# A change to a kernel

A Trainium2 kernel in raw Bass. Each change is traced through the code before it is run; then its result is given, and at the end why.

## The inputs

The reference program's inputs, by name, type and shape:

~~~text
L0_attn_X: float32 [4, 1024, 128]
L0_attn_Wq: float32 [128, 1024]
L0_attn_Wk: float32 [128, 1024]
L0_attn_Wv: float32 [128, 1024]
L0_attn_Wpost: float32 [1024, 128]
L0_ffn_router_w: float32 [8, 128]
L0_ffn_w1: float32 [8, 128, 256]
L0_ffn_w2: float32 [8, 256, 128]
L0_c: float32 [4, 128]
L0_wmod: float32 [128, 768]
L1_attn_Wq: float32 [128, 128]
L1_attn_Wk: float32 [128, 128]
L1_attn_Wv: float32 [128, 128]
L1_attn_Wo: float32 [128, 128]
L1_ffn_gate_w: float32 [8, 128]
L1_ffn_w1: float32 [8, 128, 128]
L1_ffn_b1: float32 [8, 128]
L1_ffn_w2: float32 [8, 128, 128]
L1_ffn_b2: float32 [8, 128]
L1_ffn_w3: float32 [8, 128, 128]
L1_ffn_b3: float32 [8, 128]
L1_ffn_sw1: float32 [256, 128]
L1_ffn_sw2: float32 [256, 128]
L1_ffn_sw3: float32 [128, 256]
L1_c: float32 [4, 128]
L1_wmod: float32 [128, 768]
L2_attn_wq: float32 [128, 32]
L2_attn_bq: float32 [32]
L2_attn_wqc: float32 [32, 0]
L2_attn_bqc: float32 [0]
L2_attn_wqr: float32 [128, 128]
L2_attn_bqr: float32 [128]
L2_attn_wkv: float32 [128, 32]
L2_attn_bkv: float32 [32]
L2_attn_wkr: float32 [128, 128]
L2_attn_bkr: float32 [128]
L2_attn_wkc: float32 [32, 0]
L2_attn_bkc: float32 [0]
L2_attn_wv: float32 [32, 128]
L2_attn_bv: float32 [128]
L2_attn_wo: float32 [128, 128]
L2_attn_bo: float32 [128]
L2_ffn_ln_gamma: float32 [128]
L2_ffn_ln_beta: float32 [128]
L2_ffn_abel_w: float32 [128, 128]
L2_ffn_abel_b: float32 [128]
L2_ffn_moe_gate_w: float32 [128, 8]
L2_ffn_moe_gate_b: float32 [8]
L2_ffn_ew1: float32 [8, 128, 256]
L2_ffn_eb1: float32 [8, 256]
L2_ffn_ew2: float32 [8, 256, 128]
L2_ffn_eb2: float32 [8, 128]
L2_ffn_gens: float32 [3, 128, 128]
L2_ffn_gc_w: float32 [256, 1]
L2_ffn_gc_b: float32 [1]
L2_c: float32 [4, 128]
L2_wmod: float32 [128, 768]
L3_attn_Wq_w: float32 [128, 128]
L3_attn_Wq_b: float32 [128]
L3_attn_Wk_w: float32 [128, 128]
L3_attn_Wk_b: float32 [128]
L3_attn_Wv_w: float32 [128, 128]
L3_attn_Wv_b: float32 [128]
L3_attn_Wo_w: float32 [128, 128]
L3_attn_Wo_b: float32 [128]
L3_attn_Ww_w: float32 [16, 128]
L3_attn_Ww_b: float32 [16]
L3_attn_Wr_w: float32 [16, 128]
L3_attn_Wr_b: float32 [16]
L3_ffn_gate_w: float32 [8, 128]
L3_ffn_gate_b: float32 [8]
L3_ffn_w1: float32 [8, 512, 128]
L3_ffn_b1: float32 [8, 512]
L3_ffn_w2: float32 [8, 128, 512]
L3_ffn_b2: float32 [8, 128]
L3_c: float32 [4, 128]
L3_wmod: float32 [128, 768]
~~~

## The kernel

This version passes the check below. Parts that the changes do not touch are left out, as marked.

~~~python
from contextlib import ExitStack
import concourse.bass as bass
from concourse import mybir
F32 = mybir.dt.float32
F32R = mybir.dt.float32r
BF16 = mybir.dt.bfloat16
I32 = mybir.dt.int32
U32 = mybir.dt.uint32
ALU = mybir.AluOpType
ACT = mybir.ActivationFunctionType
AX = mybir.AxisListType.X
P = 128
BATCH = 4
SEQ = 1024
TILES = SEQ // P
# ... lines 16 to 22 left out
SHIFT_A, SCALE_A, GATE_A, SHIFT_B, SCALE_B, GATE_B = range(6)
# ... lines 24 to 27 left out
def load_and_modulation(nc, t, sem, d):
# ... lines 29 to 33 left out
    with ExitStack() as ctx:
# ... lines 35 to 41 left out
        scales = t.MOD[:, :, SCALE_A:SCALE_B + 1:3, :]
        with nc.Block() as block:
            @block.sync
            def _(sp):
                sp.dma_start(cT[:], d["c_T"]).then_inc(s_c, 16)
                for l in range(LAYERS):
                    sp.dma_start(wmod[:, l, :], d[f"L{l}_wmod"]).then_inc(s_c, 16)
                for b in range(BATCH):
                    sp.dma_start(t.X[:, b * TILES:(b + 1) * TILES, :],
                                 d["L0_attn_X"][b].rearrange("(i p) f -> p i f", p=P)).then_inc(s_once, 16)
                sp.dma_start(t.ident[:], d["ident"]).then_inc(s_once, 16)
                sp.wait_ge(s_once, 16 * (BATCH + 1))
            @block.scalar
            def _(act):
                act.wait_ge(s_c, 16 * (1 + LAYERS))
                act.activation(cs[:], cT[:], ACT.Silu).then_inc(s_silu, 1)
            @block.tensor
            def _(pe):
                pe.wait_ge(s_c, 16 * (1 + LAYERS))
                pe.wait_ge(s_silu, 1)
                for l in range(LAYERS):
                    for j in range(6):
                        mm = pe.matmul(mod_ps[:, (l * 6 + j) * BATCH:(l * 6 + j + 1) * BATCH],
                                       wmod[:, l, j * P:(j + 1) * P], cs[:, l * BATCH:(l + 1) * BATCH],
                                       start=True, stop=True)
                mm.then_inc(s_mm, 1)
            @block.vector
            def _(dve):
                dve.wait_ge(s_mm, 1)
                dve.tensor_copy(t.MOD[:], mod_ps.rearrange("p (l j b) -> p l j b", l=LAYERS, j=6)).then_inc(s_v, 1)
                dve.wait_ge(s_v, 1)
                dve.tensor_scalar(scales, scales, 1.0, None, ALU.add).then_inc(s_v, 1)
                dve.tensor_scalar(sign[:], gates, 0.0, 2.0, ALU.is_ge, ALU.mult).then_inc(s_v, 1)
                dve.scalar_tensor_tensor(size[:], gates, -1.0, gates, ALU.mult, ALU.max).then_inc(s_v, 1)
                dve.wait_ge(s_v, 4)
                dve.tensor_scalar(sign[:], sign[:], -1.0, None, ALU.add).then_inc(s_v, 1)
# ... lines 78 to 84 stand in the diff
    s_add = sem(f"{name}_res_added")
    s_st, s_mv = sem(f"{name}_ln_statistics"), sem(f"{name}_ln_mean_variance")
    s_var, s_v = sem(f"{name}_ln_variance"), sem(f"{name}_ln_vector_steps")
    s_sd = sem(f"{name}_ln_deviation")
    s_xn = sem(f"{name}_ln_normalised")
    s_tr = sem(f"{name}_ln_transposed")
    s_ht = sem(f"{name}_ln_modulated")
    half = TILES // 2
    STEPS = 6
    with ExitStack() as ctx:
        xn = t.YT[:].rearrange("p (i f) -> p i f", f=P)
        st = ctx.enter_context(nc.sbuf_tensor(f"{name}_st", [P, NT, 6], F32))
        mv = ctx.enter_context(nc.sbuf_tensor(f"{name}_mv", [P, NT, 2], F32))
        sc = ctx.enter_context(nc.sbuf_tensor(f"{name}_sc", [P, 5, NT], F32))
        VAR, SD, RS, SQR, TMP = range(5)
        with nc.Block() as block:
            if load is not None:
# ... lines 102 to 107 stand in the diff
                    if add:
                        for c in (2 * b, 2 * b + 1):
                            dve.wait_ge(s_yt, c + 1)
                            x = t.X[:, c * half:(c + 1) * half, :]
                            dve.tensor_tensor(x, t.PS[:, c % 4, :].rearrange("p (i f) -> p i f", f=P), x,
                                              ALU.add).then_inc(s_add, 1)
                        dve.wait_ge(s_add, 2 * b + 2)
                    for i in range(b * TILES, (b + 1) * TILES):
                        dve.bn_stats(st[:, i, :], t.X[:, i, :]).then_inc(s_st, 1)
                def mean_variance(b):
                    dve.wait_ge(s_st, (b + 1) * TILES)
                    for i in range(b * TILES, (b + 1) * TILES):
                        dve.bn_aggr(mv[:, i, :], st[:, i, :]).then_inc(s_mv, 1)
                    dve.wait_ge(s_mv, (b + 1) * TILES)
                    tl = slice(b * TILES, (b + 1) * TILES)
                    dve.tensor_scalar(sc[:, VAR, tl], mv[:, tl, 1], EPS, None, ALU.add).then_inc(s_var, 1)
                def normalise(b):
                    tl = slice(b * TILES, (b + 1) * TILES)
# ... lines 126 to 138 left out
                    for i in range(b * TILES, (b + 1) * TILES):
                        dve.tensor_scalar(xn[:, i, :], t.X[:, i, :], sc[:, SQR, i:i + 1], sc[:, RS, i:i + 1],
# ... lines 141 to 148 left out
            def _(act):
                def modulate(b):
                    for c in (2 * b, 2 * b + 1):
                        act.wait_ge(s_tr, c + 1)
                        act.activation(t.HT[:, c * CH:(c + 1) * CH], t.PS[:, 4 + c % 4, :], ACT.Identity,
                                       bias=t.MOD[:, layer, shift, b:b + 1],
                                       scale=t.MOD[:, layer, scale, b:b + 1]).then_inc(s_ht, 1)
                for b in range(BATCH):
                    act.wait_ge(s_var, b + 1)
                    tl = slice(b * TILES, (b + 1) * TILES)
                    act.activation(sc[:, SD, tl], sc[:, VAR, tl], ACT.Sqrt).then_inc(s_sd, 1)
                    if b > 1:
                        modulate(b - 2)
                modulate(BATCH - 2)
                modulate(BATCH - 1)
            @block.tensor
            def _(pe):
                def turn_back(b):
                    for c in (2 * b, 2 * b + 1):
                        if c >= 4:
                            pe.wait_ge(s_add, c - 3)
                        for i in range(half):
                            mm = pe.transpose(t.PS[:, c % 4, i * P:(i + 1) * P],
                                              t.YT[:, (c * half + i) * P:(c * half + i + 1) * P], t.ident[:])
                        mm.then_inc(s_yt, 1)
                def turn(b):
                    for c in (2 * b, 2 * b + 1):
                        pe.wait_ge(s_xn, (c + 1) * half)
                        if c >= 4:
                            pe.wait_ge(s_ht, c - 3)
                        for i in range(half):
                            mm = pe.transpose(t.PS[:, 4 + c % 4, i * P:(i + 1) * P], xn[:, c * half + i, :], t.ident[:])
# ... lines 181 to 191 left out
def route(nc, t, sem, name, src, router, bias, kind):
# ... lines 193 to 199 left out
    with ExitStack() as ctx:
# ... lines 201 to 210 left out
        with nc.Block() as block:
            @block.tensor
            def _(pe):
                for i in range(NT):
                    mm = pe.matmul(logits_ps[:, i, :], src[:, i * P:(i + 1) * P], router, start=True, stop=True)
                mm.then_inc(s_lg, 1)
                pe.wait_ge(s_parts, 1)
                for b in range(BATCH):
                    for i in range(TILES):
                        mm = pe.transpose(gt_ps[b][0:GATE_ROWS, i * P:(i + 1) * P],
                                          g[:, b * TILES + i].rearrange("p k e -> p (k e)"), t.ident_bf[:])
                    mm.then_inc(s_tr, 1)
            @block.scalar
            def _(act):
                if kind == SOFTMAX_TOP2:
                    act.wait_ge(s_v, 3)
                    act.activation(lg[:], lg[:], ACT.Exp).then_inc(s_e, 1)
                if kind == TOP2_SOFTMAX:
                    act.wait_ge(s_v, 3)
                    act.activation(ratio[:], ratio[:], ACT.Exp).then_inc(s_e, 1)
                for b in range(BATCH):
                    act.wait_ge(s_tr, b + 1)
                    act.activation(t.GT[0:GATE_ROWS, b * SEQ:(b + 1) * SEQ], gt_ps[b][0:GATE_ROWS, 0:SEQ],
                                   ACT.Copy).then_inc(s_gt, 1)
            @block.vector
            def _(dve):
# ... lines 237 to 243 left out
                if bias is None:
# ... lines 245 to 290 left out
def experts(nc, t, sem, name, src, acc, hid, w1_d, w2_d, b1_d, b2_d, act_fn, gate_at):
    parts = hid // (2 * P)
    units = 2 * NCH
    n_w = 2 if b1_d is None else 4
# ... lines 295 to 304 left out
    with ExitStack() as ctx:
# ... lines 306 to 318 left out
        with nc.Block() as block:
            @block.sync
            def _(sp):
                def load(e, k):
                    sp.dma_start(w1[k][:], w1_d[bass.ds(e, 1)].rearrange("a p f -> p (a f)")).then_inc(s_w[k], 16)
                    sp.dma_start(w2[k][:], w2_d[bass.ds(e, 1)].rearrange("a (j p) f -> p (a j) f", p=P)).then_inc(s_w[k], 16)
                    if b1_d is not None:
                        sp.dma_start(b1[k][:], b1_d[bass.ds(e, 1)].rearrange("a p j -> p (a j)")).then_inc(s_w[k], 16)
                        sp.dma_start(b2[k][:], b2_d[bass.ds(e, 1)].rearrange("a p o -> p (a o)")).then_inc(s_w[k], 16)
                for k in range(2):
                    load(k, k)
                with sp.Fori(0, EXPERTS // 2 - 1) as i:
                    for k in range(2):
                        sp.wait_ge(s_y, (2 * i + k + 1) * NCH * parts + 2)
                        sp.sem_inc(s_free, 1)
                        sp.wait_ge(s_t, (2 * i + k + 1) * NCH + 2)
                        load(2 * i + 2 + k, k)
            @block.tensor
            def _(pe):
                def up(i, u, part):
                    k, c, n = u // NCH, u % NCH, u * parts + part
                    if c == 0 and part == 0:
                        pe.wait_ge(s_w[k], 16 * n_w * (i + 1))
                    pe.wait_ge(s_h, i * units * parts + n + 1)
# ... lines 343 to 352 left out
                def down(i, u, part):
                    k, n = u // NCH, u * parts + part
                    pe.wait_ge(s_h, i * units * parts + n + 3)
# ... lines 356 to 362 left out
                with pe.Fori(0, EXPERTS // 2) as i:
                    steps = [(u, part) for u in range(units) for part in range(parts)]
# ... lines 365 to 372 left out
            def _(act):
                act.sem_inc(s_g, 2)
                with act.Fori(0, EXPERTS // 2) as i:
                    for u in range(units):
                        k = u // NCH
                        for part in range(parts):
                            n = u * parts + part
                            act.wait_ge(s_up, i * units * parts + n + 1)
                            if act_fn is None:
                                act.wait_ge(s_h, i * units * parts + n + 1)
                                act.activation(relu[:, n % 2], up_ps[n % 2], ACT.Relu).then_inc(s_relu, 1)
                            else:
                                act.wait_ge(s_y, i * units * parts + n + 1)
# ... lines 386 to 395 left out
            def _(dve):
# ... lines 397 to 399 left out
                def square(i, u, part):
                    n = u * parts + part
                    dve.wait_ge(s_relu, i * units * parts + n + 1)
                    dve.wait_ge(s_y, i * units * parts + n + 1)
                    dve.scalar_tensor_tensor(h[:, n % 2], up_ps[n % 2], 0.0, relu[:, n % 2], ALU.max,
                                             ALU.mult).then_inc(s_h, 1)
                def weigh(i, u):
                    dve.wait_ge(s_y, i * units * parts + (u + 1) * parts + 2)
                    dve.wait_ge(s_g, i * units + u + 3)
                    dve.wait_ge(s_a, i * units + u + 1)
                    if b2_d is None:
# ... lines 411 to 414 left out
                with dve.Fori(0, EXPERTS // 2) as i:
                    for u in range(units):
                        for part in range(parts):
                            if act_fn is None:
# ... lines 419 to 423 left out
            def _(pool):
                pool.memset(acc[:], 0.0).then_inc(s_a, 2)
                with pool.Fori(0, EXPERTS // 2) as i:
                    for u in range(units):
                        c = u % NCH
                        pool.wait_ge(s_t, i * units + u + 3)
                        pool.wait_ge(s_a, i * units + u + 2)
                        part = acc[:, c * CH:(c + 1) * CH]
                        pool.tensor_tensor(part, part, gated[:, u % 2], ALU.add).then_inc(s_a, 1)
def gate_in_place(nc, t, sem, name, layer, gate):
    s = sem(f"{name}_gate_applied")
    with nc.Block() as block:
        @block.vector
        def _(dve):
            for b in range(BATCH):
                y = t.YT[:, b * SEQ:(b + 1) * SEQ]
                dve.tensor_scalar(y, y, t.MOD[:, layer, gate, b:b + 1], None, ALU.mult).then_inc(s, 1)
            dve.wait_ge(s, BATCH)
def open_gates(nc, t, sem, name, d, ctx, router, bias=None, norm=None):
# ... lines 443 to 448 left out
    with nc.sbuf_tensor(f"{name}_sel_f32", [P, 2 * EXPERTS, P], F32) as sel:
        def load(sp):
# ... lines 451 to 453 left out
            if bias is not None:
                sp.dma_start(bias_sb[:], bias.broadcast_to((P, EXPERTS))).then_inc(s, 16)
        if norm is not None:
            norm(load)
        with nc.Block() as block:
            if norm is None:
                @block.sync
                def _(sp):
                    load(sp)
            @block.gpsimd
            def _(pool):
                pool.memset(t.GT[:], 0.0).then_inc(s_c, 1)
                pool.wait_ge(s_c, 1)
            @block.vector
            def _(dve):
                dve.wait_ge(s, 48 if bias is None else 64)
                dve.tensor_copy(t.ident_bf[:], t.ident[:]).then_inc(s_k, 1)
                dve.tensor_copy(t.Sel[:], sel[:]).then_inc(s_k, 1)
                dve.wait_ge(s_k, 2)
    return router_sb[:], None if bias is None else bias_sb[:]
def ffn0(nc, t, sem, d):
    with ExitStack() as ctx:
        router, _ = open_gates(nc, t, sem, "f0", d, ctx, d["L0_router"],
                               norm=lambda load: norm_transpose(nc, t, sem, "f0", 0, SHIFT_B, SCALE_B, load))
# ... lines 478 to 480 left out
def ffn3(nc, t, sem, d, out):
# ... lines 482 to 502 left out
    with ExitStack() as ctx:
# ... lines 504 to 511 left out
        before = table[:, 0:P]
# ... lines 513 to 538 left out
        def load(sp):
# ... lines 540 to 552 left out
        norm_transpose(nc, t, sem, NAME, 3, SHIFT_B, SCALE_B, load)
        with nc.Block() as block:
            @block.sync
            def _(sp):
# ... lines 557 to 569 left out
                half = TILES // 2
                for c in range(NCH):
                    b, r = c // 2, c % 2 * (SEQ // 2)
                    sp.wait_ge(s_ad, c + 1)
                    sp.dma_start(out[b, r:r + SEQ // 2].rearrange("(i p) f -> p i f", p=P),
                                 t.X[:, c * half:(c + 1) * half, :]).then_inc(s_out, 16)
                sp.wait_ge(s_out, 16 * NCH)
            @block.gpsimd
            def _(pool):
                pool.wait_ge(s_rc, NCH)
                pool.wait_ge(s_sl, 1)
                pool.wait_ge(s_z, 16)
                for i in range(NT):
                    pool.indirect_dma_start(xs, bass.IndirectOffsetOnAxis(ap=slot[:, i:i + 1], axis=0),
                                            rows[:, i, :], None).then_inc(s_sc, 16)
                pool.wait_ge(s_rt, NCH)
                for k in range(2):
                    pool.wait_ge(s_ys[k], 16 * ((USED + 1 - k) // 2))
                for i in range(NT):
                    pool.indirect_dma_start(back[:, i, :], None, ys,
                                            bass.IndirectOffsetOnAxis(ap=slot[:, i:i + 1], axis=0)
                                            ).then_inc(s_gt[i // TILES], 16)
# ... lines 592 to 695 left out
            def _(dve):
# ... lines 697 to 772 left out
                half = TILES // 2
                for b in range(BATCH):
                    dve.wait_ge(s_gt[b], 16 * TILES)
                    for c in (2 * b, 2 * b + 1):
                        part = back[:, c * half:(c + 1) * half, :]
                        dve.tensor_tensor(part, part, gate[:, b, :].unsqueeze(1).broadcast_to([P, half, P]),
                                          ALU.mult).then_inc(s_ga, 1)
                    for c in (2 * b, 2 * b + 1):
                        dve.wait_ge(s_ga, c + 1)
                        x = t.X[:, c * half:(c + 1) * half, :]
                        dve.tensor_tensor(x, back[:, c * half:(c + 1) * half, :], x, ALU.add).then_inc(s_ad, 1)
def glu_experts(nc, t, sem, name, src, acc, w_d, b_d):
# ... lines 785 to 795 left out
    with ExitStack() as ctx:
# ... lines 797 to 805 left out
        with nc.Block() as block:
            @block.sync
            def _(sp):
                def load(e, k):
                    sp.dma_start(w[k][:], w_d[bass.ds(e, 1)].rearrange("a p j f -> p (a j) f")).then_inc(s_w[k], 16)
                    sp.dma_start(bias[k][:], b_d[bass.ds(e, 1)].rearrange("a p j -> p (a j)")).then_inc(s_w[k], 16)
                for k in range(2):
                    load(k, k)
                with sp.Fori(0, EXPERTS // 2 - 1) as i:
                    for k in range(2):
                        sp.wait_ge(s_y, (2 * i + k + 1) * NCH + 2)
                        sp.wait_ge(s_t, (2 * i + k + 1) * NCH + 2)
                        load(2 * i + 2 + k, k)
# ... lines 819 to 900 left out
            def _(pool):
                pool.memset(acc[:], 0.0).then_inc(s_a, 2)
                with pool.Fori(0, EXPERTS // 2) as i:
                    for u in range(units):
                        c = u % NCH
                        pool.wait_ge(s_t, i * units + u + 3)
                        pool.wait_ge(s_a, i * units + u + 2)
                        part = acc[:, c * CH:(c + 1) * CH]
                        pool.tensor_tensor(part, part, prod[:, u % 2], ALU.add).then_inc(s_a, 1)
# ... lines 910 to 924 left out
            def _(sp):
                sp.dma_start(w[:], d["L1_shared"]).then_inc(s_w, 16)
# ... lines 927 to 950 left out
            def _(act):
                for c in range(NCH):
                    act.wait_ge(s_u1, c + 1)
                    if c >= 2:
                        act.wait_ge(s_m, c - 1)
                    act.activation(silu[:, c % 2], u1[c % 2], ACT.Silu).then_inc(s_si, 1)
            @block.vector
            def _(dve):
                def add(c):
                    dve.wait_ge(s_y, c + 1)
                    part = acc[:, c * CH:(c + 1) * CH]
                    dve.tensor_tensor(part, y[c % 2], part, ALU.add).then_inc(s_a, 1)
                for c in range(NCH):
                    dve.wait_ge(s_u2, c + 1)
                    dve.wait_ge(s_si, c + 1)
                    if c >= 2:
                        dve.wait_ge(s_y, c - 1)
                    dve.tensor_tensor(m[:, c % 2], u2, silu[:, c % 2], ALU.mult).then_inc(s_m, 1)
                    if c:
                        add(c - 1)
                add(NCH - 1)
def ffn1(nc, t, sem, d):
    with ExitStack() as ctx:
        router, _ = open_gates(nc, t, sem, "f1", d, ctx, d["L1_router"],
                               norm=lambda load: norm_transpose(nc, t, sem, "f1", 1, SHIFT_B, SCALE_B, load))
# ... lines 976 to 1002 left out
            def _(sp):
                sp.dma_start(b1[:], d["L2_gens"]).then_inc(s_in, 16)
                sp.dma_start(table[:], d["expm_table"]).then_inc(s_in, 16)
# ... lines 1006 to 1087 left out
def norm_features(nc, t, sem, xn, d):
# ... lines 1089 to 1091 left out
    with ExitStack() as ctx:
# ... lines 1093 to 1098 left out
        with nc.Block() as block:
            @block.sync
            def _(sp):
                sp.dma_start(affine[:], d["L2_norm"]).then_inc(s_in, 16)
            @block.tensor
            def _(pe):
                def variances(c):
                    pe.wait_ge(s_sq, c + 1)
                    if c >= 2:
                        pe.wait_ge(s_v, 6 * (c - 2) + 1)
                    pe.matmul(var_ps[c % 2], ones[:], sq[:, c % 2], start=True, stop=True).then_inc(s_var, 1)
                pe.wait_ge(s_one, 1)
                for c in range(NCH):
                    if c >= 2:
                        pe.wait_ge(s_c, c - 1)
                    pe.matmul(mean_ps[c % 2], ones[:], t.HT[:, c * CH:(c + 1) * CH],
                              start=True, stop=True).then_inc(s_mean, 1)
                    if c:
                        variances(c - 1)
                variances(NCH - 1)
            @block.scalar
            def _(act):
                def roots(c):
                    act.wait_ge(s_v, 6 * c + 1)
                    act.activation(sd[:, c % 2], var[:, c % 2], ACT.Sqrt).then_inc(s_sd, 1)
                for c in range(NCH):
                    act.wait_ge(s_c, c + 1)
                    if c >= 2:
                        act.wait_ge(s_var, c - 1)
                    act.activation(sq[:, c % 2], xn[:, c * CH:(c + 1) * CH], ACT.Square).then_inc(s_sq, 1)
                    if c:
                        roots(c - 1)
                roots(NCH - 1)
            @block.vector
            def _(dve):
# ... lines 1134 to 1139 left out
                def centre(c):
                    dve.wait_ge(s_mean, c + 1)
                    part = slice(c * CH, (c + 1) * CH)
# ... lines 1143 to 1163 left out
def mix(nc, t, sem, xn, d):
# ... lines 1165 to 1167 left out
    with ExitStack() as ctx:
# ... lines 1169 to 1173 left out
        with nc.Block() as block:
            @block.sync
            def _(sp):
                sp.dma_start(wa[:], d["L2_abel_w"]).then_inc(s_in, 16)
                sp.dma_start(ba[:], d["L2_abel_b"]).then_inc(s_in, 16)
                sp.dma_start(mw[:], d["L2_mix_w"]).then_inc(s_in, 16)
                sp.dma_start(mb[:], d["L2_mix_b"].broadcast_to((P, 1))).then_inc(s_in, 16)
            @block.tensor
            def _(pe):
# ... lines 1183 to 1191 left out
                for c in range(NCH):
                    part = slice(c * CH, (c + 1) * CH)
# ... lines 1194 to 1202 left out
            def _(act):
                def gates(c):
                    act.wait_ge(s_z, c + 1)
                    if c >= 2:
                        act.wait_ge(s_v, 3 * (c - 1))
                    act.activation(g[:, c % 2], t.PS[:, 4 + c % 2, :], ACT.Sigmoid, bias=mb[:, 0:1]).then_inc(s_g, 1)
                act.wait_ge(s_in, 64)
                for c in range(NCH):
                    act.wait_ge(s_p, c + 1)
                    if c >= 2:
                        act.wait_ge(s_v, 3 * (c - 1))
                    act.activation(abel[:, c % 2], t.PS[:, c % 2, :], ACT.Gelu, bias=ba[:, 0:1]).then_inc(s_a, 1)
                    if c:
                        gates(c - 1)
                gates(NCH - 1)
            @block.vector
            def _(dve):
# ... lines 1220 to 1225 left out
                for c in range(NCH):
                    k = c % 2
                    part = slice(c * CH, (c + 1) * CH)
# ... lines 1229 to 1242 left out
def ffn2(nc, t, sem, d):
    with ExitStack() as ctx:
        xn = ctx.enter_context(nc.sbuf_tensor("f2_xn", [P, TOK], F32))
        t.C = ctx.enter_context(nc.sbuf_tensor("expm_C", [P, P], F32))
        norm_transpose(nc, t, sem, "f2", 2, SHIFT_B, SCALE_B)
# ... lines 1248 to 1254 left out
HEADS = 16
HD = P // HEADS
def attention3(nc, t, sem, d):
# ... lines 1258 to 1263 left out
    with ExitStack() as ctx:
# ... lines 1265 to 1275 left out
        def load(sp):
# ... lines 1277 to 1280 left out
        norm_transpose(nc, t, sem, "a3", 3, SHIFT_A, SCALE_A, load)
        with nc.Block() as block:
            @block.tensor
            def _(pe):
# ... lines 1285 to 1290 left out
                for s in range(BATCH):
                    pe.wait_ge(s_o, s + 1)
                    for half in range(2):
                        c = 2 * s + half
                        if c >= 2:
                            pe.wait_ge(s_ot, c - 1)
                        for i in range(4):
                            j = 4 * half + i
                            mm = pe.transpose(t.PS[:, 4 + half, i * P:(i + 1) * P],
                                              o[:, s % 2, j * P:(j + 1) * P], t.ident[:])
                        mm.then_inc(s_tr, 1)
                    for half in range(2):
                        c = 2 * s + half
# ... lines 1304 to 1306 left out
                        pe.matmul(t.PS[:, 6 + half, :], wo[:], ot[:, c * CH:(c + 1) * CH], start=True,
                                  stop=True).then_inc(s_y, 1)
            @block.scalar
            def _(act):
                act.wait_ge(s_v, 1)
                act.activation(nrm[:], n2[:], ACT.Sqrt).then_inc(s_act, 1)
                act.activation(qkv[:, :, W:COLS], qkv[:, :, W:COLS], ACT.Sigmoid).then_inc(s_act, 1)
                for c in range(NCH):
                    act.wait_ge(s_tr, c + 1)
                    act.activation(ot[:, c * CH:(c + 1) * CH], t.PS[:, 4 + c % 2, :], ACT.Copy).then_inc(s_ot, 1)
            @block.vector
            def _(dve):
# ... lines 1319 to 1331 left out
                for half, buf in ((0, prod), (1, sv)):
                    tl = slice(half * NT // 2, (half + 1) * NT // 2)
                    sq = buf[:].rearrange("p a b -> p (a b)").rearrange("p (i f) -> p i f", f=2 * P)
                    dve.tensor_tensor(sq, qkv[:, tl, Q:V], qkv[:, tl, Q:V], ALU.mult).then_inc(s_s, 1)
                for half, buf in ((0, prod), (1, sv)):
                    tl = slice(half * NT // 2, (half + 1) * NT // 2)
                    sq = buf[:].rearrange("p a b -> p (a b)").rearrange("p (i f) -> p i f", f=2 * P)
                    dve.wait_ge(s_s, half + 1)
# ... lines 1340 to 1352 left out
                def finish(s):
# ... lines 1354 to 1358 left out
                    tl = slice(s * TILES, (s + 1) * TILES)
# ... lines 1360 to 1388 left out
            def _(pool):
                FIRST, EACH = 9, 3
                for s in range(BATCH):
                    pool.wait_ge(s_s, s + 3)
                    pool.wait_ge(s_v, FIRST + 2 + EACH * s)
                    pool.tensor_tensor(sv[:].rearrange("p s (h e) -> p (s h) e", e=HD),
                                       qkv[:, :, V:W].rearrange("p i (h e) -> p i h e", e=HD),
                                       bcast(score[:], HD), ALU.mult).then_inc(s_sv, 1)
def causal_attention(nc, t, sem, name, layer, w_d, rows, rope_d, bias_d, down_d, scale):
    J, GROUPS = 4, HEADS // 4
    ITS = BATCH * GROUPS
    STEPS = 12
    LAG, RING, STACKS = 2, 4, 3
    ROWS, K9 = 64, HD + 1
    WIDTH = [512, 384, 256, 128, 512, 512, 512, 512, 512, 384, 256, 128]
    biased = bias_d is not None
    def keys_of(s):
        return (0, s) if s < 4 else (1, s - 4)
    def tile_of(s):
        if s < 4:
            return 3 - s, 0, 0
        return (s, 0, 2) if s < 8 else (15 - s, CH, 3)
    def masked(s):
        return s < 4 or s >= 8
    def halved(s):
        return WIDTH[s] > CH // 2 and s not in (0, 4)
    events = []
    def prologue(b, k):
        if k < 4:
            events.append(("R", b, k // 2, k % 2))
        elif k == 4:
            if biased:
                events.extend([("D", b, 0), ("D", b, 1)])
            events.append(("G", b))
        elif k < 7:
# ... lines 1424 to 1430 stand in the diff
            for p in range(2):
                events.append(("Q", it, s, p))
                if x >= 0 and (p == 0 or halved(x % STEPS)):
                    events.append(("W", x, p))
            if s in (3, STEPS - 1) and it + 1 < ITS:
                events.append(("M", it + 1, int(s > 3)))
            if x >= 0:
                if x % STEPS in (3, STEPS - 1):
                    events.append(("A", 2 * (x // STEPS) + int(x % STEPS == STEPS - 1)))
            if x >= 1 and (x - 1) % STEPS in (3, STEPS - 1):
                events.append(("H", 2 * ((x - 1) // STEPS) + int((x - 1) % STEPS == STEPS - 1)))
            if s == 0 and it >= 0:
# ... lines 1443 to 1454 stand in the diff
                events.append(("O", b - 1, s - 5))
            if it >= 0 and g == 0 and b > 0 and s in (7, 8):
                events.append(("Y", b - 1, s - 7))
    for x in (ITS * STEPS - 2, ITS * STEPS - 1):
        events.extend([("W", x, p) for p in range(2) if p == 0 or halved(x % STEPS)])
    events.append(("A", 2 * ITS - 1))
    events.append(("H", 2 * ITS - 1))
    events += [("O", BATCH - 1, c) for c in range(2)] + [("Y", BATCH - 1, c) for c in range(2)]
    at_s, at_t = {}, {}
    ns = nt = 0
    for e in events:
        if e[0] == "Q":
            if e[1] + 1 < ITS:
                at_s["S", e[1] + 1, e[2], e[3]] = ns
                ns += 1
            if e[1] >= 0:
                for j in (2 * e[3], 2 * e[3] + 1):
                    at_t["T", e[1], e[2], j] = nt
# ... lines 1473 to 1479 left out
    s_in, s_cst, s_ones = sem(f"{name}_loaded"), sem(f"{name}_constants"), sem(f"{name}_ones_set")
# ... lines 1481 to 1488 left out
    s_sp = sem(f"{name}_parts_written")
# ... lines 1490 to 1492 left out
    with ExitStack() as ctx:
        def sb(n, s, dt=F32):
            return ctx.enter_context(nc.sbuf_tensor(f"{name}_{n}", s, dt))
        split = nc.dram_tensor(f"{name}_split", [2, 2, 2 * GROUPS, 2, 2 * HD, SEQ], F32, kind="Internal").ap()
# ... lines 1497 to 1502 left out
        mask = sb("mask", [P, P])
        qs, ks = sb("qs", [P, STACKS, 2, SEQ], F32R), sb("ks", [P, STACKS, 2, SEQ], F32R)
        vst = sb("vst", [P, 2, TILES, HEADS * K9 + ROWS - K9])
        probs = sb("p", [P, RING, J, CH])
        nm, nms = sb("nmax", [P, 2, 5, J, 4]), sb("nmaxs", [P, 2, 2, 2, 2, 2, 4], F32R)
        nmt = sb("nmaxt", [8 * J, 2, P], F32R)
        at, rec = sb("at", [P, CH]), sb("rec", [P, 2, 4, J])
        o, o_t = sb("o", [P, 2, TILES, P]), sb("ot", [P, SEQ])
        pair_ps = [t.PS[:, 2 * k:2 * k + 2, :] for k in range(2)]
        bank_ps = [t.PS[:, 4 + k, :] for k in range(3)]
        at_ps = t.PS[:, 7, :]
        def load(sp):
            sp.dma_start(w[:], w_d).then_inc(s_in, 16)
            sp.dma_start(rope[:], rope_d).then_inc(s_in, 16)
            sp.dma_start(mask[:], rows["causal"]).then_inc(s_in, 16)
            if biased:
                sp.dma_start(bias[:], bias_d[0]).then_inc(s_in, 16)
# ... lines 1520 to 1541 stand in the diff
                            q, k = split[b % 2, :, 2 * g + h]
                            row = ROWS * h
                            for part in range(2):
                                sp.dma_start(qs[row + 2 * part * HD:row + 2 * (part + 1) * HD, it % STACKS].bitcast(F32),
                                             q[part].rearrange("(e p) f -> e (p f)", p=2).unsqueeze(0)
                                             .broadcast_to((2, HD, 2 * SEQ))).then_inc(s_ld[it % STACKS], 16)
                            sp.dma_start(ks[row:row + 4 * HD, it % STACKS].bitcast(F32),
                                         k.rearrange("k (e p) f -> (k e) (p f)", p=2).unsqueeze(0)
                                         .broadcast_to((2, 2 * HD, 2 * SEQ))).then_inc(s_ld[it % STACKS], 16)
                        for h in range(2):
                            row = ROWS * h + 4 * HD
                            sp.dma_start(qs[row:row + 2, it % STACKS].bitcast(F32),
                                         qs[row + 2:row + 4, it % STACKS].bitcast(F32)).then_inc(s_ld[it % STACKS], 16)
                    elif e[0] == "N":
                        _, it, c = e
                        k = 2 * it + c
                        sp.wait_ge(s_tf, at_t[e] + 1)
                        for h in range(2):
                            for p in range(2):
                                row = ROWS * h + 4 * HD
                                sp.dma_start(qs[row:row + 2, it % STACKS, p, c * CH:(c + 1) * CH].bitcast(F32)
                                             .rearrange("a (i f) -> a i f", f=P),
# ... lines 1564 to 1572 stand in the diff
                        k = 4 * b + 2 * c + r
                        pool.wait_ge(s_sf, at_s[e] + 1)
                        if b:
                            pool.wait_ge(s_lo, 4 * b)
                        pool.tensor_tensor(rot[:, r, c * CH:(c + 1) * CH], cosx[:, k % 2], sinx[:, k % 2],
                                           ALU.add).then_inc(s_ro, 1)
                    elif e[0] == "G":
                        b = e[1]
                        for c in range(2):
                            for r in range(2):
                                part = slice(c * CH, (c + 1) * CH)
                                pool.wait_ge(s_hi, 4 * b + 2 * c + r + 1)
                                pool.tensor_tensor(low[:, r, part], rot[:, r, part], high[:, r, part].bitcast(F32),
                                                   ALU.subtract).then_inc(s_lo, 1)
                    elif e[0] == "M":
                        _, it, c = e
                        k = 2 * it + c
                        done = 2 * k
# ... lines 1591 to 1605 left out
            def _(pe):
# ... lines 1607 to 1616 left out
                def quad(it, s, p):
                    new = it + 1
                    if it >= 0:
# ... lines 1620 to 1622 left out
                        for h in range(2):
                            tp = bank(("T", it, s, 2 * p + h))
                            r = ROWS * h
                            pe.matmul(tp[:, 0:WIDTH[s]], ks[r:r + ROWS, it % STACKS, p, kt * P:(kt + 1) * P],
                                      qs[r:r + ROWS, it % STACKS, p, (c + 1) * CH - WIDTH[s]:(c + 1) * CH],
                                      start=True, stop=True).then_inc(s_tq, 1)
                    if new < ITS:
# ... lines 1630 to 1633 left out
                        for h in range(2):
                            r = ROWS * h
                            mm = pe.matmul(ps[:, h, 0:WIDTH[s]], qs[r:r + ROWS, new % STACKS, p, i * P:(i + 1) * P],
                                           ks[r:r + ROWS, new % STACKS, p, k0:k0 + WIDTH[s]], start=True, stop=True)
                        mm.then_inc(s_sq, 1)
                pe.wait_ge(s_in, LOADED)
                pe.wait_ge(s_ones, 2)
                pe.wait_ge(s_cst, 2 if biased else 1)
                weighed = 0
                for e in events:
                    if e[0] == "Q":
                        quad(*e[1:])
                    elif e[0] == "W":
                        it, s = divmod(e[1], STEPS)
                        b, g = divmod(it, GROUPS)
                        c, kt = keys_of(s)
                        half = e[2]
                        if kt == 0 and half == 0:
                            pe.wait_ge(s_at, 2 * it + c)
                            pe.wait_ge(s_tf, at_t["V", b, 1] + 1)
                        if half == 0:
# ... lines 1655 to 1658 left out
                        q0 = CH // 2 * half if halved(s) else 0
                        q1 = CH // 2 if halved(s) and not half else WIDTH[s]
                        for j in range(J):
                            mm = pe.matmul(at_ps[32 * j:32 * j + 32, CH - WIDTH[s] + q0:CH - WIDTH[s] + q1],
                                           vst[:, b % 2, kt, (g * J + j) * K9:(g * J + j) * K9 + 32],
# ... lines 1664 to 1704 left out
                    elif e[0] == "O":
                        _, b, c = e
                        pe.wait_ge(s_sf, at_s["H", 2 * GROUPS * (b + 1) - 1] + 1)
# ... lines 1708 to 1717 left out
            def _(act):
                act.wait_ge(s_in, LOADED)
                act.wait_ge(s_cst, 2 if biased else 1)
# ... lines 1721 to 1723 left out
                for e in events:
                    if e[0] == "Q" and e[1] >= 0:
# ... lines 1726 to 1729 left out
                        for j in (2 * p, 2 * p + 1):
                            act.activation(probs[:, x % RING, j, 0:WIDTH[s]], filled(("T", it, s, j))[:, 0:WIDTH[s]],
                                           ACT.Exp, scale=scale).then_inc(s_tf, 1)
# ... lines 1733 to 1736 left out
                        if k:
                            act.wait_ge(s_sq, at_s["H", k - 1] + 1)
                        act.activation(at[:], at_ps, ACT.Copy).then_inc(s_at, 1)
                    elif e[0] == "N":
                        _, it, c = e
                        k = 2 * it + c
                        ps = filled(e)
                        if k >= 2:
                            act.wait_ge(s_mr[c], 64 * it)
                        act.activation(nmt[:, k % 2, :], ps[0:8 * J, 0:P], ACT.Copy).then_inc(s_tf, 1)
                    elif e[0] == "D":
                        _, b, c = e
                        ps = filled(e)
                        if b:
                            act.wait_ge(s_tq, at_t["V", b - 1, 1] + 1)
                        act.activation(latent[0:32, c * CH:(c + 1) * CH], ps[0:32, :], ACT.Gelu,
                                       bias=bd[:, 0:1]).then_inc(s_tf, 1)
# ... lines 1754 to 1760 stand in the diff
                                part = slice(c * CH, (c + 1) * CH)
                                act.wait_ge(s_ro, k)
                                if biased:
                                    act.activation(rot[:, r, part], rot[:, r, part], ACT.Gelu).then_inc(s_ge, 1)
                                    act.wait_ge(s_ge, k)
                                act.activation(high[:, r, part], rot[:, r, part], ACT.Copy).then_inc(s_hi, 1)
                    elif e[0] == "V":
                        _, b, c = e
                        ps = filled(e)
                        if b >= 2:
                            act.wait_ge(s_pv, (b - 1) * GROUPS * STEPS)
                        for i in range(4 * c, 4 * c + 4):
                            a = act.activation(vst[:, b % 2, i, 0:HEADS * K9].rearrange("p (h e) -> p h e", e=K9)[:, :, 0:HD], ps[:, (i % 4) * P:(i % 4 + 1) * P]
                                               .rearrange("p (h e) -> p h e", e=HD), ACT.Copy)
                        a.then_inc(s_tf, 1)
                    elif e[0] == "O":
                        _, b, c = e
# ... lines 1778 to 1782 left out
            def _(dve):
# ... lines 1784 to 1786 left out
                if biased:
                    dve.memset(latent[32:33, :], 1.0).then_inc(s_cst, 1)
# ... lines 1789 to 1792 left out
                for e in events:
                    if e[0] == "Q" and e[1] + 1 < ITS:
# ... lines 1795 to 1816 left out
                    elif e[0] == "H":
                        k = e[1]
                        it, c = divmod(k, 2)
                        b, g = divmod(it, GROUPS)
# ... lines 1821 to 1829 left out
                    elif e[0] == "R":
                        _, b, c, r = e
                        k = 4 * b + 2 * c + r
                        part = slice(c * CH, (c + 1) * CH)
# ... lines 1834 to 1844 left out
                    elif e[0] == "Y":
                        _, b, c = e
                        ps = filled(e)
                        dve.tensor_scalar(t.YT[:, b * SEQ + c * CH:b * SEQ + (c + 1) * CH], ps[:, 0, :],
                                          bias[:, 5:6] if biased else 0.0, t.MOD[:, layer, GATE_A, b:b + 1],
# ... lines 1850 to 1855 left out
def attention0(nc, t, sem, d):
    WIDE = 64
    PAIRS = HEADS // 2
    NS, NB = 8, 16
    scale = WIDE ** -0.5
# ... lines 1861 to 1873 left out
    s_sp = sem("a0_inverse_sums_copied")
    s_at = sem("a0_heads_normalised")
    s_ge, s_y, s_yt, s_z = sem("a0_gelu"), sem("a0_output"), sem("a0_gated"), sem("a0_input_added")
    with ExitStack() as ctx:
# ... lines 1878 to 1882 left out
        qs, kh, kl = (sb(n, [P, 2, SEQ], F32R) for n in ("qs", "kh", "kl"))
        vst = sb("vst", [P, TILES, P])
# ... lines 1885 to 1899 left out
        first.append(("W", TILES - 1))
        second.append(("W", TILES - 1))
        orders = [first, second]
        def load(sp):
# ... lines 1904 to 1906 left out
        norm_transpose(nc, t, sem, "a0", 0, SHIFT_A, SCALE_A, load)
        with nc.Block() as block:
            @block.sync
            def _(sp):
                with sp.Fori(0, BATCH) as b:
                    with sp.Fori(0, PAIRS) as p:
                        it = b * PAIRS + p
                        sp.wait_ge(s_pj, it * 4 + 4)
                        sp.dma_start(wqk[:].rearrange("p h r f -> p (h r f)"),
                                     d["L0_qk"][bass.ds(p + 1, 1)].rearrange("a p h r f -> p (a h r f)")).then_inc(s_wq, 16)
                        sp.wait_ge(s_vp, it * 2 + 3)
                        sp.dma_start(wv[:], d["L0_v"][bass.ds(p + 1, 1)].rearrange("a p f -> p (a f)")).then_inc(s_wv, 16)
                sp.wait_ge(s_wv, 16 * (BATCH * PAIRS + 1))
            @block.gpsimd
            def _(pool):
                pool.sem_inc(s_rb, 1)
                pool.sem_inc(s_dg, 2)
                pool.memset(ones[:], 1.0).then_inc(s_one, 1)
                with pool.Fori(0, BATCH * PAIRS) as it:
                    for c in range(2):
                        pool.wait_ge(s_rc, it * 2 + c + 2)
                        pool.wait_ge(s_rb, it * 2 + c + 1)
                        pool.tensor_tensor(diag[:], t.ident[:].unsqueeze(1).broadcast_to((P, NS, P)),
                                           bcast(rec[:, c], P), ALU.mult).then_inc(s_dg, 1)
            @block.tensor
            def _(pe):
# ... lines 1933 to 1944 left out
                def score(J, c, n):
# ... lines 1946 to 1949 left out
                    q = qs[:, j, (4 * c + i) * P:(4 * c + i + 1) * P]
                    for part in (kh, kl):
                        for g in range(2):
                            mm = pe.matmul(score_ps[n % 2][:, g * CH:(g + 1) * CH], q, part[:, j, g * CH:(g + 1) * CH],
                                           start=(part is kh), stop=(part is kl))
                    mm.then_inc(s_S, 1)
                def weigh(it, c, kt):
# ... lines 1957 to 1963 left out
                    for j in range(2):
                        pe.matmul(at_ps[WIDE * j:WIDE * (j + 1), :], vst[:, kt, WIDE * j:WIDE * (j + 1)],
# ... lines 1966 to 2023 left out
            def _(act):
                def split_high(J, k):
                    h, r = k // 2, k % 2
                    act.wait_ge(s_pj, J * 4 + k + 1)
                    dst = (qs, kh)[r][:, h, :]
                    act.activation(dst, score_ps[r], ACT.Copy, scale=scale if r == 0 else 1.0).then_inc(s_hi, 1)
# ... lines 2030 to 2041 left out
                with act.Fori(0, BATCH) as b:
                    act.wait_ge(s_vp, b * PAIRS * 2 + 1)
                    act.activation(hb[:], t.HT[:, bass.ds(b * SEQ, SEQ)], ACT.Copy).then_inc(s_hb, 1)
                    with act.Fori(0, PAIRS) as p:
# ... lines 2046 to 2048 left out
                        act.activation(vst[:, 4:8, :].rearrange("p i f -> p (i f)"), blk_ps[1], ACT.Copy).then_inc(s_va, 1)
# ... lines 2050 to 2073 left out
            def _(dve):
                def split_low(J, k):
                    h, r = k // 2, k % 2
                    dve.wait_ge(s_hi, J * 4 + k + 1)
                    if r == 0:
                        rows = qs[WIDE:, h, :]
                        dve.scalar_tensor_tensor(rows, score_ps[0][WIDE:], scale, rows.bitcast(F32), ALU.mult,
# ... lines 2081 to 2093 left out
                def normalise(it, p, c):
                    dve.wait_ge(s_rb, it * 2 + c + 2)
                    dve.wait_ge(s_at, it * 2 + c + 1)
                    dve.tensor_copy(spread[:], rec_ps).then_inc(s_sp, 1)
                    dve.wait_ge(s_sp, it * 2 + c + 1)
# ... lines 2099 to 2110 left out
                with dve.Fori(0, BATCH) as b:
                    with dve.Fori(0, PAIRS) as p:
# ... lines 2113 to 2115 left out
                        dve.tensor_copy(vst[:, 0:4, :].rearrange("p i f -> p (i f)"), blk_ps[0]).then_inc(s_vd, 1)
# ... lines 2117 to 2144 left out
def program(nc, d, out):
    with ExitStack() as ctx:
# ... lines 2147 to 2149 left out
        def sem(name):
            in_use.append(nc.alloc_semaphore(name))
            return in_use[-1]
        def clear_semaphores():
            nc.clear_and_free_semaphores(in_use)
            nc.all_engine_barrier()
            in_use.clear()
        t = Memory()
        t.first = True
        t.X, t.HT, t.YT = sb("X", [P, NT, P]), sb("HT", [P, TOK]), sb("YT", [P, TOK])
# ... lines 2160 to 2168 left out
def layout(inputs):
# ... lines 2170 to 2174 left out
    out = {"L0_attn_X": c(a("L0_attn_X")),
           "c_T": c(np.concatenate([a(f"L{l}_c") for l in range(LAYERS)]).T)}
    for l in range(LAYERS):
        out[f"L{l}_wmod"] = c(a(f"L{l}_wmod"))
# ... lines 2179 to 2270 left out
~~~

## The check

Each version is built for the chip and then run in the instruction-level simulator with its race detector on. The run must end, and the outputs must be finite and agree with the reference within bounds. A version can fail by a data race, a semaphore race, a deadlock, NaN or inf, wrong values, a read of memory that it has not written, or a refusal by the build. The simulator fills memory that was never written with NaN and refuses most reads of bytes that still belong to an earlier tile.

## Change 1, to the kernel above

~~~diff
--- before.py
+++ after.py
@@ -78,7 +78,7 @@
                 dve.wait_ge(s_v, 5)
                 dve.scalar_tensor_tensor(gates, size[:], 0.25, sign[:], ALU.max, ALU.mult).then_inc(s_v, 1)
                 dve.wait_ge(s_v, 6)
-def norm_transpose(nc, t, sem, name, layer, shift, scale, load=None):
+def norm_transpose(nc, t, sem, name, layer, shift, scale, load=None, clear=None):
     add = not t.first
     t.first = False
     s_yt = sem(f"{name}_res_transposed")
@@ -102,6 +102,10 @@
                 @block.sync
                 def _(sp):
                     load(sp)
+            if clear is not None:
+                @block.gpsimd
+                def _(pool):
+                    clear(pool)
             @block.vector
             def _(dve):
                 def statistics(b):
@@ -1424,7 +1428,7 @@
             events.append(("V", b, k - 5))
     for k in range(7):
         prologue(0, k)
-    events += [("X", 0), ("L", 0)]
+    events += [("X", 0, 0), ("L", 0)]
     for it in range(-1, ITS):
         for s in range(STEPS):
             x = it * STEPS + s - LAG
@@ -1443,12 +1447,13 @@
                 events.append(("N", it, 1))
             if s == 4 and it + 1 < ITS:
                 events.append(("N", it + 1, 0))
-            late = it >= 0 and (it + 2) % GROUPS == 0
-            if s == (7 if late else 1) and it + 2 < ITS:
+            if it == 0 and s == 0:
+                events.append(("X", 0, 1))
+            if s == 1 and it + 2 < ITS:
                 events.append(("L", it + 2) if it >= 0 else ("L", 1))
-            if s == 1 and late and it + 2 < ITS:
-                events.append(("X", (it + 2) // GROUPS))
             b, g = divmod(it, GROUPS)
+            if it >= 0 and g == 1 and b + 1 < BATCH and s == 9:
+                events += [("X", b + 1, 0), ("X", b + 1, 1)]
             if it >= 0 and g == 1 and b + 1 < BATCH and 4 <= s < 11:
                 prologue(b + 1, s - 4)
             if it >= 0 and g == 0 and b > 0 and s in (5, 6):
@@ -1520,22 +1525,27 @@
                 sp.dma_start(wd[:], down_d).then_inc(s_in, 16)
                 sp.dma_start(bd[:], bias_d[1]).then_inc(s_in, 16)
         LOADED = 16 * (6 if biased else 3)
-        norm_transpose(nc, t, sem, name, layer, SHIFT_A, SCALE_A, load)
+        def clear(pool):
+            pool.memset(ks[:].bitcast(F32), 1.0).then_inc(s_ones, 1)
+            pool.memset(qs[:].bitcast(F32), 0.0).then_inc(s_ones, 1)
+            pool.memset(vst[:], 1.0).then_inc(s_cst, 1)
+        norm_transpose(nc, t, sem, name, layer, SHIFT_A, SCALE_A, load, clear)
         with nc.Block() as block:
             @block.sync
             def _(sp):
                 sp.wait_ge(s_ones, 2)
                 for e in events:
                     if e[0] == "X":
-                        b = e[1]
+                        _, b, half = e
+                        pairs, parts = slice(half * GROUPS, (half + 1) * GROUPS), slice(half * P // 2, (half + 1) * P // 2)
                         sp.wait_ge(s_lo, 4 * (b + 1))
                         for r in range(2):
                             for k, part in enumerate((high, low)):
-                                sp.dma_start(split[b % 2, r, :, k], part[:, r].bitcast(F32)).then_inc(s_sp, 16)
+                                sp.dma_start(split[b % 2, r, pairs, k], part[parts, r].bitcast(F32)).then_inc(s_sp, 16)
                     elif e[0] == "L":
                         it = e[1]
                         b, g = divmod(it, GROUPS)
-                        sp.wait_ge(s_sp, 64 * (b + 1))
+                        sp.wait_ge(s_sp, 128 * b + 64 * (1 if g < 2 else 2))
                         if it >= STACKS:
                             sp.wait_ge(s_tq, at_t["T", it - STACKS, STEPS - 1, 3] + 1)
                         for h in range(2):
@@ -1564,9 +1574,6 @@
                                              nmt[16 * h + 8 * p:16 * h + 8 * p + 8, k % 2, :].bitcast(F32)).then_inc(s_mr[c], 16)
             @block.gpsimd
             def _(pool):
-                pool.memset(ks[:].bitcast(F32), 1.0).then_inc(s_ones, 1)
-                pool.memset(qs[:].bitcast(F32), 0.0).then_inc(s_ones, 1)
-                pool.memset(vst[:], 1.0).then_inc(s_cst, 1)
                 for e in events:
                     if e[0] == "R":
                         _, b, c, r = e
@@ -1754,7 +1761,7 @@
                     elif e[0] == "G":
                         b = e[1]
                         if b:
-                            act.wait_ge(s_sp, 64 * b)
+                            act.wait_ge(s_sp, 128 * b)
                         for c in range(2):
                             for r in range(2):
                                 k = 4 * b + 2 * c + r + 1
~~~

### Trace

1. Hunks in order.
 - `norm_transpose` gains `clear=None`.
 - A gpsimd body calling `clear(pool)` is added to its block.
 - The event `("X", 0)` becomes `("X", 0, 0)`.
 - `("X", 0, 1)` is added at it=0, s=0. The late `L` events move from s == 7 to s == 1. `X` for b+1, both halves, goes to g == 1, s == 9.
 - Three memsets (`ks`, `qs`, `vst`) move from the attention block into `clear`.
 - Each `X` writes half of `split`'s pairs from 64 partitions of `high`/`low`.
 - The `L` wait on `s_sp` becomes `128 * b + 64 * (1 if g < 2 else 2)`.
 - The ScalarE `G` wait becomes `128 * b`.

2. The moved memsets. `ks`, `qs` and `vst` are made by `sb(...)` above the `clear` definition, and `clear` is called through `norm_transpose` after that. Each has its own SBUF tensor, and the printed lines of the norm phase, `clear` apart, touch none of the three: they touch `xn` (a view of `t.YT`), `st`, `mv`, `sc`, `t.X`, `t.PS`, `t.HT`, `t.MOD`, `t.ident` and what `load` writes. The increments are unchanged: `s_ones` gets 2 and `s_cst` gets 1, plus 1 from `dve.memset(latent[32:33, :], 1.0)` when biased. The waits `sp.wait_ge(s_ones, 2)`, `pe.wait_ge(s_ones, 2)` and the `s_cst` waits remain. Whether the left-out part of `norm_transpose` already has a gpsimd body is not shown. GpSimd writes only SBUF here, which is legal.

3. Shapes of the halves. HD = 8 and GROUPS = 4, so `split` is [2, 2, 8, 2, 16, 1024]. For half 0, `pairs` is 0:4 and `parts` is 0:64; for half 1, 4:8 and 64:128. The destination `split[b % 2, r, pairs, k]` is [4, 16, 1024], which is 64 rows of 1024, and the source `part[parts, r]` is [64, 1024]. Pair q holds partitions 16q to 16q+15 in both the old and the new form. The source partitions come from dim 0, so the addressing is sound.

4. Which pairs does a load read? `split[b % 2, :, 2 * g + h]` for h = 0, 1: g=0 reads 0 and 1, g=1 reads 2 and 3, g=2 reads 4 and 5, g=3 reads 6 and 7. So g < 2 needs half 0 alone and the others need half 1. The intended dependence is right.

5. Semaphore counts. One `X` half issues 2 x 2 = 4 DMAs of 16, which is 64. A batch adds 128. The threshold for batch b, g < 2 is 128b + 64, and for g >= 2 it is 128b + 128. The totals match; the next step looks at what is in flight at each wait.

6. First trips on the sync queue. `X(0,0)` issues 4 DMAs. `L(0)` waits `s_sp` >= 64 with exactly 64 issued, so all must have landed. At it=-1, s=1, `L(1)` waits 64, already met. At it=0, s=0, `X(0,1)` issues 64 more. At it=0, s=1, `L(2)` waits 128 with 128 issued. At it=1, s=1, `L(3)` waits 128. Each of these waits is either for everything issued or already satisfied, so batch 0 is closed.

7. Middle trip. At it=1, b=0, g=1, s=9, the line `events += [("X", b + 1, 0), ("X", b + 1, 1)]` places both halves of batch 1 back to back. `X(1,0)` waits `s_lo` >= 8 and issues 4 DMAs; `X(1,1)` waits the same value, already met, and issues 4 more. `s_sp` stands at 128 and will reach 256. The next load is at it=2, s=1: `L(4)`, with b=1, g=0. It waits `128 * 1 + 64 * 1` = 192 while 128 increments from eight DMAs are outstanding.

8. Can 192 be met without half 0 landed? The increments of half 1's four DMAs go to the same `s_sp`. The Trainium skill on DMA states that completion is not FIFO per issuing engine, and that two in-flight DMAs sharing one semaphore can let a wait pass on the later one's early increments, calling for one semaphore per in-flight slot. So 192 can be reached by, for example, most of half 0 plus part of half 1, with a half 0 write still out.

9. Does another line force completion between? Between `X(1,1)` and `L(4)` the sync engine runs only `N` events in the printed code, whose wait is `s_tf`, and which add to `s_mr[c]`. The ScalarE `G` wait for b=1 is 128, and precedes `X(1,*)`, since G(1) is placed at it=1, s=8 (`prologue(1, 4)`). The next `G` is batch 2's, at it=5, s=8, waiting 256, far after `L(4)`. Nothing printed waits for 256 before `L(6)` at it=4, s=1. `L(4)`'s `s_tq` wait concerns stack reuse by it=1, not `split`. The suspicion stands: the wait can be met by different increments.

10. What did the old order do? `X(1)` was issued at it=2, s=1 and `L(4)` at s=7 waited 128 with 128 issued, a full count. The kernel's other streams also use one semaphore per slot (`s_ld[it % STACKS]`, `s_w[k]`, `s_mr[c]`). The partial count is new.

11. Remaining batches. At it=5, `X(2,0)` and `X(2,1)` take `s_sp` from 256 to 384, and `L(8)` at it=6 waits 320; the same holds for batch 3 with `L(12)` at 448. The last g >= 2 loads wait full counts.

12. Deadlock question. `X(1,0)` needs `s_lo` 8, from the pool's `G(1)`, which needs `s_hi` from ScalarE's `G(1)`, which needs `s_sp` 128 from `X(0,1)`, issued at it=0. In every engine's event order these precede, so no cycle appears.

13. Buffer reuse. ScalarE overwrites `high` for batch b only after `s_sp` 128b, a full count of earlier halves. The pool writes `low` after `s_hi`, hence after that too. `split[0]` is rewritten by `X(2)` at it=5, while its last reader `L(3)` was placed at it=1 and its stack is consumed at it=3. These are ordered.

14. Weighing. The certain structural fault is the wait of 192 in `L(4)`, with 128 worth of increments unordered on `s_sp`; a stale read of `split` follows from it as a possible DRAM race. The wait is the earlier and more direct violation, so a semaphore race is the forecast. The remaining doubt is whether the detector treats DMAs of one queue as ordered.

Verdict before the run: it fails with a semaphore race (chance of passing: 10 in 100).

### Result

The version failed with a semaphore race.

~~~text
SemaphoreRace: SP (I-3353) waits for semaphore $118 a1_parts_written >= 192, which can be met by SP (I-3338) (incremented it to 144), SP (I-3339) (incremented it to 160), SP (I-3340) (incremented it to 176), SP (I-3341) (incremented it to 192) and also by SP (I-3343) (incremented it to 208), SP (I-3344) (incremented it to 224), SP (I-3345) (incremented it to 240), SP (I-3346) (incremented it to 256): on hardware the wait may pass after either.
~~~

## Trying a fix

Steps 7 and 8 found this. I-3338 to I-3341 are the half 0 writes and I-3343 to I-3346 the half 1 writes; `L(4)` waits for 192 of 256 on `a1_parts_written`. A repair must count the halves apart, which keeps the early writes and the half-wise loads.

~~~diff
--- before.py
+++ after.py
@@ -1492,5 +1492,5 @@
     s_ld = [sem(f"{name}_stacks_loaded_{k}") for k in range(STACKS)]
     s_mr = [sem(f"{name}_maxima_placed_{c}") for c in range(2)]
-    s_sp = sem(f"{name}_parts_written")
+    s_sp = [sem(f"{name}_parts_written{k}") for k in range(2)]
     s_ro, s_ge = sem(f"{name}_rotated"), sem(f"{name}_gelu")
     s_hi, s_lo = sem(f"{name}_high_parts"), sem(f"{name}_low_parts")
@@ -1542,9 +1542,9 @@
                         for r in range(2):
                             for k, part in enumerate((high, low)):
-                                sp.dma_start(split[b % 2, r, pairs, k], part[parts, r].bitcast(F32)).then_inc(s_sp, 16)
+                                sp.dma_start(split[b % 2, r, pairs, k], part[parts, r].bitcast(F32)).then_inc(s_sp[half], 16)
                     elif e[0] == "L":
                         it = e[1]
                         b, g = divmod(it, GROUPS)
-                        sp.wait_ge(s_sp, 128 * b + 64 * (1 if g < 2 else 2))
+                        sp.wait_ge(s_sp[g // 2], 64 * (b + 1))
                         if it >= STACKS:
                             sp.wait_ge(s_tq, at_t["T", it - STACKS, STEPS - 1, 3] + 1)
@@ -1762,5 +1762,6 @@
                         b = e[1]
                         if b:
-                            act.wait_ge(s_sp, 128 * b)
+                            for written in s_sp:
+                                act.wait_ge(written, 64 * b)
                         for c in range(2):
                             for r in range(2):
~~~

Each half now adds 64 per batch to its own semaphore, and `L(4)` waits for all 128 on half 0's. Batch b + 1 cannot add before ScalarE's `G` has waited for both halves of batch b, so no later increment can stand in. One more semaphore is needed in this phase. A left-out use of `s_sp`, or a fault in the earlier loads or moved memsets hidden until now, remains possible, but the printed orders hold. Chance of passing: 84 in 100.

The patched version passed the check.

The run confirms that counting the halves apart removes the race, and it shows no second fault; the patched version was not run on a chip. The patch cures the fault with no added order for the loads. It gives up one more semaphore and no overlap. Counting the halves apart is not the only repair, though the text before the patch says that a repair must do so. Another place is the event order: `("X", b + 1, 1)` could follow the first load of batch b + 1, as in batch 0. The moved memsets were not tested alone.

## Why change 1 failed

A wait for a count proves its own DMAs only if no other increment, unordered with both the wait and the counted ones, can stand in. Before the change, every wait on `s_sp` asked for all that was issued by then. A chip could be harmed too: the Trainium skill's DMA page reports stale reads on trn2 when two in-flight DMAs share a semaphore. Here load 4 could read bytes of `split[1]` not yet written. That stale read is not run.

The trace in hindsight. The forecast was right. Steps 7 and 8 decided it.

Step 6 holds, and step 11's 320 and 448 recount correctly. Step 9's search for an intervening wait covered the printed sync lines.

The result settles step 14's doubt for this wait: the checker does not treat the increments of these DMAs on one semaphore as ordered, though they are issued from one queue. Step 12's deadlock question is answered by the patched version, which keeps the event order and ran to its end. Step 2 left open whether `norm_transpose` already had a gpsimd body; the patched version keeps that hunk, so the check accepts it.

To carry over. When one group of DMAs is split into parts that share a semaphore, compare each wait's value with everything issued on it by then; a wait below that total can be met by the later part's increments, unless those are ordered after the wait or after the increments that it counts.
